# A change to a kernel

A Trainium2 kernel in raw Bass. Each change is traced through the code before it is run; then its result is given, and at the end why.

## The inputs

The reference program's inputs, by name, type and shape:

~~~text
L0_attn_x: float32 [4, 1024, 128]
L0_attn_ln1_w: float32 [128]
L0_attn_ln1_b: float32 [128]
L0_attn_ln2_w: float32 [128]
L0_attn_ln2_b: float32 [128]
L0_attn_time_decay: float32 [128]
L0_attn_time_first: float32 [128]
L0_attn_tmk: float32 [128]
L0_attn_tmv: float32 [128]
L0_attn_tmr: float32 [128]
L0_attn_att_kw: float32 [128, 128]
L0_attn_att_vw: float32 [128, 128]
L0_attn_att_rw: float32 [128, 128]
L0_attn_att_ow: float32 [128, 128]
L0_attn_f_tmk: float32 [128]
L0_attn_f_tmr: float32 [128]
L0_attn_f_kw: float32 [512, 128]
L0_attn_f_rw: float32 [128, 128]
L0_attn_f_vw: float32 [128, 512]
L0_ffn_Wr: float32 [8, 128]
L0_ffn_W1: float32 [8, 512, 128]
L0_ffn_b1: float32 [8, 512]
L0_ffn_W2: float32 [8, 128, 512]
L0_ffn_b2: float32 [8, 128]
~~~

## The kernel

This version passes the check below. Parts that the changes do not touch are left out, as marked.

~~~python
import numpy as np
import concourse.bass as bass
from concourse import mybir
from contextlib import ExitStack
P = 128
BATCH, TIME, CH = 4, 1024, 128
TOK = 512
NT = TOK // P
CHUNKS = BATCH * TIME // TOK
PAIR = TIME // TOK
EXP = 8
HID = 512
HC = HID // P
EPS = 1e-5
NEG_BIG = -1e38
MASKED = -3e38
(LN1_W, LN1_B, LN2_W, LN2_B, DECAY, FIRST, TMK, TMV, TMR, F_TMK, F_TMR) = range(11)
VECTORS = 11
PROJ = ("k", "v", "r", "o", "fr")
PAIRS = HC // 2
CUT = 3
BY_VECTOR = [[True, True], [True, True], [True, False], [True, False], [True, False], [True, False],
             [True, True], [True, True]]
VECTOR_PAIRS = sum(map(sum, BY_VECTOR))
def pair_count(e, j):
    flat = [v for row in BY_VECTOR for v in row]
    n = e * PAIRS + j
    return sum(v == flat[n] for v in flat[:n + 1])
EVENTS = dict(
    up_done=EXP * HC, y_done=EXP, k_ps=1, v_ps=1, r_ps=1, xnT_ps=1, zT_ps=1, logit_ps=1, wT_ps=1,
    o_ps=1, h2T_ps=1, fr_ps=1, fk_ps=HC, fv_ps=1, fin_ps=1,
    gelu_done=EXP * HC, k_sb=1, v_sb=1, h1_ready=1, exp_done=1, rt_ready=1, ed_ready=1, wT_sb=1,
    h2_ready=1, th_ready=1, x_hi_ready=1, act_hi=EXP * PAIRS - VECTOR_PAIRS, relu_done=HC, kk_ready=HC,
    y_taken=EXP, xsplit=1, dve_lo=VECTOR_PAIRS, stat1=1, norm1=1, mix1=1, args_ready=1, logit_sb=1, ed_arg=1, w_ready=1,
    rw_ready=1, bb_ready=1, x1_ready=1, stat2=1, norm2=1, mix2=1, fin_ready=1, out_ready=1,
    moe_added=EXP - 1, rstd1=1, rstd2=1, n2_ready=1, den_ready=1, xs_ready=1,
    pool_hi=VECTOR_PAIRS, pool_lo=EXP * PAIRS - VECTOR_PAIRS,
    x_loaded=16, w_stored=16, w_spread_a=16, w_spread_b=16, out_stored=16,
)
AHEAD = dict(
    tensor=("fin_ps", "fk_ps", "fv_ps", "o_ps"), vector=("fin_ready", "mix2", "out_ready"),
    gpsimd=("moe_added",), sync=("out_stored",),
)
def build(nc, x, vec, projs, fk, fv, wr, w1, b1, w2, b2, out):
    f32, f32r = mybir.dt.float32, mybir.dt.float32r
    ALU, ACT, AX = mybir.AluOpType, mybir.ActivationFunctionType, mybir.AxisListType
    ctx = ExitStack()
    with ctx:
        def sb(name, shape, dt=f32):
            return ctx.enter_context(nc.sbuf_tensor(name, shape, dt))
        def sem(name):
            return ctx.enter_context(nc.semaphore(name))
# ... lines 53 to 58 left out
        wr_hi, wr_lo = sb("wr_hi", [P, EXP], f32r), sb("wr_lo", [P, EXP], f32r)
# ... lines 60 to 63 left out
        ident = sb("ident", [P, P])
# ... lines 65 to 80 left out
        eq2, tie2 = sb("eq2", [P, NT, EXP]), sb("tie2", [P, NT, EXP])
        pick1, pick2 = sb("pick1", [P, NT, EXP]), sb("pick2", [P, NT, EXP])
        m1, m2 = sb("m1", [P, NT]), sb("m2", [P, NT])
        f1, f2 = sb("f1", [P, NT]), sb("f2", [P, NT])
        gap, ed = sb("gap", [P, NT]), sb("ed", [P, NT])
        dn, g1, g2 = sb("dn", [P, NT]), sb("g1", [P, NT]), sb("g2", [P, NT])
        wa, wb = sb("wa", [P, NT, EXP]), sb("wb", [P, NT, EXP])
        w_tok = sb("w_tok", [P, NT, EXP])
        wT = sb("wT", [EXP, TOK])
        w_bc = sb("w_bc", [P, EXP, TOK])
        x_hi = [sb(f"x_hi{i}", [P, TOK], f32r) for i in range(2)]
        x_lo = [sb(f"x_lo{i}", [P, TOK], f32r) for i in range(2)]
        h1 = [sb(f"h1_{i}", [P, 1 + TOK]) for i in range(2)]
        h2 = [sb(f"h2_{i}", [P, 1 + TOK]) for i in range(2)]
        dif = sb("dif", [P, TOK])
        xk, xv, xr = (sb(n, [P, TOK]) for n in ("xk", "xv", "xr"))
        kT, vT = sb("kT", [P, TOK]), sb("vT", [P, TOK])
        rt = kT
        pp, aa, bb = (sb(n, [P, 1 + TOK]) for n in ("pp", "aa", "bb"))
        ex = sb("ex", [P, 4, TOK])
        E1B, E2B, E1, E2 = range(4)
        n2, num, den, rw = (sb(n, [P, TOK]) for n in ("n2", "num", "den", "rw"))
        e2v, th, fin, pm = rw, n2, num, den
        xk2, xr2 = den, rw
        kk = ex
        g_raw = sb("g_raw", [P, HC, TOK])
        g_hi, g_lo = sb("g_hi", [P, 2, HC, TOK], f32r), sb("g_lo", [P, 2, HC, TOK], f32r)
# ... lines 108 to 110 left out
        def bank(name):
            return ctx.enter_context(nc.psum_tensor(name, [P, TOK], f32))
        H = [bank(f"ps_h{i}") for i in range(3)]
        Y = bank("ps_y")
        A = [bank(f"ps_a{i}") for i in range(4)]
        FK_BANKS = (2, 3, 1, 2)
        w_dram = nc.dram_tensor("w_scratch", [CHUNKS, EXP, TOK], f32, kind="Internal").ap()
        x_t = x.rearrange("(q n p) c -> q p n c", n=NT, p=P)
        out_t = out.rearrange("(q n p) c -> q p n c", n=NT, p=P)
        S = {name: sem(name) for name in EVENTS}
        vec_in, wr_in, late_in = sem("vec_in"), sem("wr_in"), sem("late_in")
        const_ready, dve_const, negw_ready = sem("const_ready"), sem("dve_const"), sem("negw_ready")
        wr_rounded, wr_split = sem("wr_rounded"), sem("wr_split")
        UNITS = 2 * EXP
        unit_in = [sem(f"unit_in{u}") for u in range(UNITS)]
        roundings = sem("roundings")
        unit_rounded, unit_split = sem("unit_rounded"), sem("unit_split")
        def unit_raw(u):
            return ex[:, u % 12, :] if u % 12 < 4 else w_bc[:, u - 4, :]
        def unit_part(u, w1_part, w2_part):
            return (w2_part if u % 2 else w1_part)[:, u // 2, :]
        dve_step, pool_step, act_step = sem("dve_step"), sem("pool_step"), sem("act_step")
        def until(eng, name, b, off, k):
            n = EVENTS[name]
            least = n * off + k
            ahead = n if any(name in names for names in AHEAD.values()) else 0
            if isinstance(b, int):
                if PAIR * n * b + least > 0:
                    eng.wait_ge(S[name], PAIR * n * b + least + ahead)
            else:
                assert least + ahead > 0, (name, off, k)
                eng.wait_ge(S[name], b * (PAIR * n) + (least + ahead))
        def signal_ahead(eng, which):
            for name in AHEAD[which]:
                eng.sem_inc(S[name], EVENTS[name])
        half_step = [0]
        def steps(eng, own):
            count = [0]
            def step(ins):
                count[0] += 1
                ins.then_inc(own, 1)
                return count[0]
            def after(n):
                if n:
                    eng.wait_ge(own, n)
            def restart():
                if count[0]:
                    eng.wait_ge(own, count[0])
                    eng.sem_clear(own)
                    count[0] = 0
                    half_step[0] = 0
            return step, after, restart
        def schedule(eng, slot, restart=None):
            for e in range(CUT):
                slot(0, 0, e)
            if restart:
                restart()
            with eng.Fori(0, CHUNKS // PAIR - 1) as b:
                for off, es in ((0, range(CUT, EXP)), (1, range(EXP)), (2, range(CUT))):
                    for e in es:
                        slot(b, off, e)
                if restart:
                    restart()
            last = CHUNKS // PAIR - 1
            for off, es in ((0, range(CUT, EXP)), (1, range(EXP))):
                for e in es:
                    slot(last, off, e)
        def has(b, off):
            return not isinstance(b, int) or 0 <= PAIR * b + off < CHUNKS
        def bcast(t):
            return t[:].rearrange("p (n o) -> p n o", o=1).to_broadcast([P, NT, EXP])
        block = ctx.enter_context(nc.Block())
        @block.sync
        def _(sp):
# ... lines 185 to 188 left out
            def load_unit(u):
                sp.dma_start(unit_raw(u), unit_part(u, w1, w2)).then_inc(unit_in[u], 16)
            def spread(q, half):
                name = ("w_spread_a", "w_spread_b")[half]
                until(sp, "y_taken", 0, q - 1, EXP // 2 * (half + 1))
                es = slice(half * EXP // 2, (half + 1) * EXP // 2)
                sp.dma_start(w_bc[:, es, :], w_dram[q:q + 1, es, :].to_broadcast([P, EXP // 2, TOK]))\
                  .then_inc(S[name], 16)
            def keep_w(q):
                until(sp, "wT_sb", 0, q, 1)
                sp.dma_start(w_dram[q], wT[:]).then_inc(S["w_stored"], 16)
                until(sp, "w_stored", 0, q, 16)
            def load(q):
                until(sp, "xs_ready", 0, q - 2, 1)
                until(sp, "x_loaded", 0, q - 1, 16)
                sp.dma_start(x_tok[q % 2][:], x_t[q]).then_inc(S["x_loaded"], 16)
            def store(q):
                until(sp, "out_ready", 0, q, 1)
                sp.dma_start(out_t[q], xs_tok[:]).then_inc(S["out_stored"], 16)
# ... lines 208 to 236 left out
        def _(pe):
            def split_mm(dst, w_h, w_l, a_h, a_l):
                nc.tensor.matmul(dst, w_h, a_h, start=True, stop=False)
                nc.tensor.matmul(dst, w_h, a_l, start=False, stop=False)
                return nc.tensor.matmul(dst, w_l, a_h, start=False, stop=True)
            def up(b, off, e):
                for m in range(HC):
                    i = HC * e + m
                    if i == 0:
                        until(pe, "xsplit", b, off, 1)
                    if i >= 3:
                        until(pe, "gelu_done", b, off, i - 2)
                    else:
                        until(pe, "gelu_done", b, off - 1, (31, 32, 30)[i])
                    cols = slice(m * P, (m + 1) * P)
                    split_mm(H[i % 3][:], w1_hi[:, e, cols], w1_lo[:, e, cols], x_hi[off % 2][:],
                             x_lo[off % 2][:]).then_inc(S["up_done"], 1)
            def down(b, off, e):
                until(pe, "y_taken", b, off, e)
                for m in range(HC):
                    if m % 2 == 0:
                        j = m // 2
                        until(pe, "dve_lo" if BY_VECTOR[e][j] else "pool_lo", b, off, pair_count(e, j))
                    w_h, w_l = (t[:, e, m * P:(m + 1) * P] for t in (w2_hi, w2_lo))
                    nc.tensor.matmul(Y[:], w_h, g_hi[:, e % 2, m, :], start=(m == 0), stop=False)
                    nc.tensor.matmul(Y[:], w_h, g_lo[:, e % 2, m, :], start=False, stop=False)
                    last = nc.tensor.matmul(Y[:], w_l, g_hi[:, e % 2, m, :], start=False, stop=(m == HC - 1))
                last.then_inc(S["y_done"], 1)
            def turn(dst, src, name):
                for n in range(NT):
                    last = nc.tensor.transpose(dst[:, n * P:(n + 1) * P], src(n), ident[:])
                last.then_inc(S[name], 1)
            def front(b, off):
                until(pe, "norm1", b, off, 1)
                until(pe, "relu_done", b, off - 2, HC)
                turn(A[2], lambda n: xn_tok[off % 2][:, n, :], "xnT_ps")
                turn(A[3], lambda n: z_tok[:, n, :], "zT_ps")
            def router(b, off):
                until(pe, "xsplit", b, off, 1)
                until(pe, "out_ready", b, off - 2, 1)
                for n in range(NT):
                    cols = slice(n * P, (n + 1) * P)
                    last = split_mm(A[1][:, n * EXP:(n + 1) * EXP], x_hi[off % 2][:, cols], x_lo[off % 2][:, cols],
                                    wr_hi[:], wr_lo[:])
                last.then_inc(S["logit_ps"], 1)
            def turn_w(b, off):
                until(pe, "w_ready", b, off, 1)
                for n in range(NT):
                    last = nc.tensor.transpose(A[1][0:EXP, n * P:(n + 1) * P], w_tok[:, n, :], ident[:])
                last.then_inc(S["wT_ps"], 1)
            def channel_out(b, off):
                until(pe, *(("v_sb", b, off + 1, 1) if has(b, off + 1) else ("relu_done", b, off, HC - 1)))
                for j in range(HC):
                    until(pe, "kk_ready", b, off, j + 1)
                    last = nc.tensor.matmul(A[1][:], fv_sb[:, j, :], kk[:, j, :], start=(j == 0), stop=(j == HC - 1))
                last.then_inc(S["fv_ps"], 1)
            def finish_turn(b, off):
                until(pe, "fin_ready", b, off, 1)
                turn(A[1], lambda n: fin[:, n * P:(n + 1) * P], "fin_ps")
            def slot(b, off, e):
                first = isinstance(b, int) and PAIR * b + off == 0
                if first:
                    pe.wait_ge(unit_split, 2 * (e + 1) + 1)
                if e + 1 < EXP:
                    up(b, off, e + 1)
                elif has(b, off + 1):
                    up(b, off + 1, 0)
                if e == 0:
                    if first:
                        pe.wait_ge(late_in, 16 * 3)
                    until(pe, "mix1", b, off, 1)
                    until(pe, "th_ready", b, off - 1, 1)
                    nc.tensor.matmul(A[0][:], proj_sb[:, 0, :], xk[:], start=True, stop=True).then_inc(S["k_ps"], 1)
                    until(pe, "relu_done", b, off - 1, HC - 1)
                    nc.tensor.matmul(A[1][:], proj_sb[:, 1, :], xv[:], start=True, stop=True).then_inc(S["v_ps"], 1)
                if e == 2 and not first:
                    finish_turn(b, off - 1)
                if e == 6:
                    until(pe, "norm2", b, off, 1)
                    until(pe, *(("h1_ready", b, off + 1, 1) if has(b, off + 1)
                                else ("relu_done", b, off - 1, HC)))
                    turn(A[3], lambda n: z2_tok[:, n, :], "h2T_ps")
                if e == 7:
                    until(pe, "mix2", b, off, 1)
                    until(pe, "x1_ready", b, off, 1)
                    nc.tensor.matmul(A[0][:], proj_sb[:, 4, :], xr2[:], start=True, stop=True).then_inc(S["fr_ps"], 1)
                    for j in range(HC):
                        if j == 0:
                            until(pe, *(("xsplit", b, off + 1, 1) if has(b, off + 1)
                                        else ("relu_done", b, off - 1, HC)))
                        if j == 1:
                            until(pe, "h2_ready", b, off, 1)
                        if j == 2:
                            until(pe, *(("wT_sb", b, off + 1, 1) if has(b, off + 1)
                                        else ("out_ready", b, off - 1, 1)))
                        if j == 3:
                            until(pe, "relu_done", b, off, 1)
                        nc.tensor.matmul(A[FK_BANKS[j]][:], fk_sb[:, j * P:(j + 1) * P], xk2[:],
                                         start=True, stop=True).then_inc(S["fk_ps"], 1)
                if first:
                    pe.wait_ge(unit_split, 2 * e + 2)
                down(b, off, e)
                if e == 0 and not first:
                    channel_out(b, off - 1)
                if e == 1:
                    until(pe, "k_sb", b, off, 1)
                    nc.tensor.matmul(A[0][:], proj_sb[:, 2, :], xr[:], start=True, stop=True).then_inc(S["r_ps"], 1)
                    if has(b, off + 1):
                        front(b, off + 1)
                if e == 3 and has(b, off + 1):
                    router(b, off + 1)
                if e == 4:
                    until(pe, "rw_ready", b, off, 1)
                    for n in range(NT):
                        last = nc.tensor.matmul(A[0][:, n * P:(n + 1) * P], rw[:, n * P:(n + 1) * P], proj_sb[:, 3, :],
                                                start=True, stop=True)
                    last.then_inc(S["o_ps"], 1)
                if e == 6 and has(b, off + 1):
                    turn_w(b, off + 1)
                if first and e == CUT - 1:
                    pe.wait_ge(unit_split, UNITS)
            signal_ahead(pe, "tensor")
            pe.wait_ge(const_ready, 2)
            front(0, 0)
            pe.wait_ge(unit_split, 1)
            up(0, 0, 0)
            pe.wait_ge(wr_split, 1)
            router(0, 0)
            turn_w(0, 0)
            schedule(pe, slot)
            last = CHUNKS // PAIR - 1
            channel_out(last, 1)
            finish_turn(last, 1)
        @block.scalar
        def _(act):
            act.dma_start(proj_sb[:], projs).then_inc(late_in, 16)
            act.dma_start(fk_sb[:], fk).then_inc(late_in, 16)
            act.dma_start(fv_sb[:], fv).then_inc(late_in, 16)
            def gelu(b, off, e):
                def round_pair(j):
                    until(act, "gelu_done", b, off, HC * e + 2 * j + 2)
                    until(act, "y_done", b, off, e - 1)
                    nc.scalar.activation(g_hi[:, e % 2, 2 * j:2 * j + 2, :], g_raw[:, 2 * j:2 * j + 2, :], ACT.Copy)\
                      .then_inc(S["act_hi"], 1)
                for m in range(HC):
                    i = HC * e + m
                    if m % 2 == 0:
                        before, j = (e - 1) % EXP, m // 2
                        until(act, "dve_lo" if BY_VECTOR[before][j] else "pool_lo", b, off if e else off - 1,
                              pair_count(before, j))
                    until(act, "up_done", b, off, i + 1)
                    nc.scalar.activation(g_raw[:, m, :], H[i % 3][:], ACT.Gelu,
                                         bias=b1_sb[:, e, m:m + 1]).then_inc(S["gelu_done"], 1)
                    if m == 2 and not BY_VECTOR[e][0]:
                        round_pair(0)
                if not BY_VECTOR[e][1]:
                    round_pair(1)
            def scaled(b, off, h, src, w_col, b_col, name, freed):
                until(act, freed, b, off - 1, 1)
                if off % 2 == 1:
                    until(act, name, b, off - 1, 1)
                    nc.scalar.activation(h[1][:, 0:1], h[0][:, TOK:TOK + 1], ACT.Copy)
                nc.scalar.activation(h[off % 2][:, 1:1 + TOK], src, ACT.Identity, bias=vec_sb[:, b_col:b_col + 1],
                                     scale=vec_sb[:, w_col:w_col + 1]).then_inc(S[name], 1)
            def front(b, off):
                until(act, "xnT_ps", b, off, 1)
                until(act, "up_done", b, off - 2, EXP * HC)
                nc.scalar.activation(x_hi[off % 2][:], A[2][:], ACT.Copy).then_inc(S["x_hi_ready"], 1)
                until(act, "zT_ps", b, off, 1)
                scaled(b, off, h1, A[3][:], LN1_W, LN1_B, "h1_ready", "mix1")
            def take_w(b, off):
                until(act, "wT_ps", b, off, 1)
                until(act, "w_stored", b, off - 1, 16)
                nc.scalar.activation(wT[:], A[1][0:EXP, :], ACT.Copy).then_inc(S["wT_sb"], 1)
            def slot(b, off, e):
                if e + 1 < EXP:
                    gelu(b, off, e + 1)
                elif has(b, off + 1):
                    gelu(b, off + 1, 0)
                if e == 0:
                    until(act, "k_ps", b, off, 1)
                    until(act, "rw_ready", b, off - 1, 1)
                    nc.scalar.activation(kT[:], A[0][:], ACT.Copy).then_inc(S["k_sb"], 1)
                    until(act, "v_ps", b, off, 1)
                    nc.scalar.activation(vT[:], A[1][:], ACT.Copy).then_inc(S["v_sb"], 1)
                if e == 1:
                    until(act, "args_ready", b, off, 1)
                    nc.scalar.activation(ex[:], ex[:], ACT.Exp).then_inc(S["exp_done"], 1)
                if e == 2:
                    until(act, "r_ps", b, off, 1)
                    until(act, "args_ready", b, off, 1)
                    nc.scalar.activation(rt[:], A[0][:], ACT.Tanh, scale=0.5).then_inc(S["rt_ready"], 1)
                    if has(b, off + 1):
                        front(b, off + 1)
                if e == 6:
                    until(act, "h2T_ps", b, off, 1)
                    scaled(b, off, h2, A[3][:], LN2_W, LN2_B, "h2_ready", "mix2")
                if e == 7:
                    if has(b, off + 1):
                        take_w(b, off + 1)
                    until(act, "fr_ps", b, off, 1)
                    nc.scalar.activation(th[:], A[0][:], ACT.Tanh, scale=0.5).then_inc(S["th_ready"], 1)
                    until(act, "fv_ps", b, off - 1, 1)
                    for j in range(HC + 1):
                        if j < HC:
                            until(act, "fk_ps", b, off, j + 1)
                            nc.scalar.activation(kk[:, j, :], A[FK_BANKS[j]][:], ACT.Relu)\
                              .then_inc(S["relu_done"], 1)
                        if j > 0:
                            until(act, "relu_done", b, off, j)
                            nc.scalar.activation(kk[:, j - 1, :], kk[:, j - 1, :], ACT.Square)\
                              .then_inc(S["kk_ready"], 1)
            act.wait_ge(vec_in, 16 * 3)
            nc.scalar.activation(negw[:], vec_sb[:, DECAY:DECAY + 1], ACT.Exp).then_inc(act_step, 1)
            act.wait_ge(act_step, 1)
            nc.scalar.activation(negw[:], negw[:], ACT.Copy, scale=-1.0).then_inc(negw_ready, 1)
            act.wait_ge(dve_const, 2)
            front(0, 0)
            gelu(0, 0, 0)
            take_w(0, 0)
            schedule(act, slot)
        @block.vector
        def _(dve):
            V = nc.vector
            step, after, restart = steps(dve, dve_step)
            def stats(src, bn, mv, ve, name):
                for n in range(NT):
                    t = step(V.bn_stats(bn[:, n, :], src[:, n, :]))
                for n in range(NT):
                    after(t - NT + 1 + n)
                    u = step(V.bn_aggr(mv[:, n, :], bn[:, n, :]))
                after(u)
                V.tensor_scalar(ve[:].rearrange("p (n o) -> p n o", o=1), mv[:, :, 1:2], EPS, None, ALU.add)\
                 .then_inc(S[name], 1)
            def normalize(dst, src, mv, r):
                for n in range(NT):
                    last = V.tensor_scalar(dst[:, n, :], src[:, n, :], mv[:, n, 0:1], r[:, n:n + 1],
                                           ALU.subtract, ALU.mult)
                return last
            def front_stats(b, off):
                until(dve, "x_loaded", b, off, 16)
                stats(x_tok[off % 2], bn1, mv1, ve1, "stat1")
            def front_norm(b, off):
                until(dve, "rstd1", b, off, 1)
                until(dve, "h2T_ps", b, off - 2, 1)
                until(dve, "zT_ps", b, off - 1, 1)
                normalize(xn_tok[off % 2], x_tok[off % 2], mv1, ra)
                normalize(z_tok, x_tok[off % 2], mv1, rz).then_inc(S["norm1"], 1)
            def split_x(b, off):
                until(dve, "x_hi_ready", b, off, 1)
                V.tensor_tensor(x_lo[off % 2][:], A[2][:], x_hi[off % 2][:].bitcast(f32), ALU.subtract)\
                 .then_inc(S["xsplit"], 1)
            def split_g(b, off, e, j):
                if not BY_VECTOR[e][j]:
                    return
                until(dve, "pool_hi", b, off, pair_count(e, j))
                part = slice(2 * j, 2 * j + 2)
                V.tensor_tensor(g_lo[:, e % 2, part, :], g_raw[:, part, :], g_hi[:, e % 2, part, :].bitcast(f32),
                                ALU.subtract).then_inc(S["dve_lo"], 1)
            def mixes(h, diff, outs, name):
                now, before = h[:, 1:1 + TOK], h[:, 0:TOK]
                after(step(V.tensor_tensor(diff[:], now, before, ALU.subtract)))
                for dst, mu in outs:
                    last = V.scalar_tensor_tensor(out=dst[:], in0=diff[:], scalar=vec_sb[:, mu:mu + 1], in1=before,
                                                  op0=ALU.mult, op1=ALU.add)
                last.then_inc(S[name], 1)
            def mix1(b, off):
                until(dve, "h1_ready", b, off, 1)
                until(dve, "r_ps", b, off - 1, 1)
                until(dve, "mix2", b, off - 1, 1)
                mixes(h1[off % 2], dif, ((xk, TMK), (xv, TMV), (xr, TMR)), "mix1")
            def first_best(src, peak, same, tie_, f, pick):
                after(step(V.tensor_reduce(out=peak[:], in_=src[:], op=ALU.max, axis=AX.X)))
                after(step(V.tensor_tensor(same[:], src[:], bcast(peak), ALU.is_equal)))
                after(step(V.tensor_tensor(tie_[:], same[:], rank[:].rearrange("p (o e) -> p o e", o=1)
                                           .to_broadcast([P, NT, EXP]), ALU.mult)))
                after(step(V.tensor_reduce(out=f[:], in_=tie_[:], op=ALU.max, axis=AX.X)))
                after(step(V.tensor_tensor(pick[:], tie_[:], bcast(f), ALU.is_equal)))
            def choose(b, off):
                until(dve, "logit_ps", b, off, 1)
                V.tensor_copy(lg[:].rearrange("p n e -> p (n e)"), A[1][:, 0:NT * EXP]).then_inc(S["logit_sb"], 1)
                until(dve, "logit_sb", b, off, 1)
                first_best(lg, m1, eq, tie, f1, pick1)
                after(step(V.scalar_tensor_tensor(out=lg2[:], in0=pick1[:], scalar=MASKED, in1=lg[:],
                                                  op0=ALU.mult, op1=ALU.add)))
            def choose_second(b, off):
                first_best(lg2, m2, eq2, tie2, f2, pick2)
                V.tensor_tensor(gap[:], m2[:], m1[:], ALU.subtract).then_inc(S["ed_arg"], 1)
            def weigh(b, off):
                until(dve, "ed_ready", b, off, 1)
                after(step(V.tensor_scalar(dn[:], ed[:], 1.0, None, ALU.add)))
                after(step(V.reciprocal(g1[:], dn[:])))
                t = step(V.tensor_tensor(g2[:], ed[:], g1[:], ALU.mult))
                u = step(V.tensor_tensor(wa[:], pick1[:], bcast(g1), ALU.mult))
                after(t)
                v = step(V.tensor_tensor(wb[:], pick2[:], bcast(g2), ALU.mult))
                after(v)
                until(dve, "wT_ps", b, off - 1, 1)
                V.tensor_tensor(w_tok[:], wa[:], wb[:], ALU.add).then_inc(S["w_ready"], 1)
            def state_max(b, off):
                until(dve, "k_sb", b, off, 1)
                until(dve, "rw_ready", b, off - 1, 1)
                for t, start in ((pp, NEG_BIG), (aa, 0.0), (bb, 0.0)):
                    s = step(V.tensor_copy(t[:, 0:1], t[:, TOK:TOK + 1]) if off % 2 else V.memset(t[:, 0:1], start))
                after(s)
                half_step[0] = step(V.tensor_tensor_scan(
                    pp[:, 1:1 + TOK], negw[:, 0:1].to_broadcast([P, TOK]), kT[:], pp[:, 0:1], ALU.add, ALU.max))
            def state_args(b, off):
                before, now = pp[:, 0:TOK], pp[:, 1:1 + TOK]
                u = vec_sb[:, FIRST:FIRST + 1]
                until(dve, "fk_ps", b, off - 1, HC)
                after(half_step[0])
                m = step(V.scalar_tensor_tensor(out=pm[:], in0=kT[:], scalar=u, in1=before, op0=ALU.add, op1=ALU.max))
                until(dve, "fv_ps", b, off - 1, 1)
                V.scalar_tensor_tensor(out=ex[:, E1B, :], in0=before, scalar=negw[:, 0:1], in1=now,
                                       op0=ALU.add, op1=ALU.subtract)
                V.tensor_tensor(ex[:, E2B, :], kT[:], now, ALU.subtract)
                after(m)
                V.tensor_tensor(ex[:, E1, :], before, pm[:], ALU.subtract)
                V.scalar_tensor_tensor(out=ex[:, E2, :], in0=kT[:], scalar=u, in1=pm[:],
                                       op0=ALU.add, op1=ALU.subtract).then_inc(S["args_ready"], 1)
            def scan_weights(b, off):
                until(dve, "exp_done", b, off, 1)
                until(dve, "v_sb", b, off, 1)
                until(dve, "fr_ps", b, off - 1, 1)
                V.tensor_tensor_scan(bb[:, 1:1 + TOK], ex[:, E1B, :], ex[:, E2B, :], bb[:, 0:1],
                                     ALU.mult, ALU.add).then_inc(S["bb_ready"], 1)
                half_step[0] = step(V.tensor_tensor(e2v[:], ex[:, E2B, :], vT[:], ALU.mult))
            def scan_values(b, off):
                after(half_step[0])
                after(step(V.tensor_tensor_scan(aa[:, 1:1 + TOK], ex[:, E1B, :], e2v[:], aa[:, 0:1],
                                                ALU.mult, ALU.add)))
                until(dve, "fin_ps", b, off - 1, 1)
                half_step[0] = step(V.tensor_tensor(num[:], ex[:, E1, :], aa[:, 0:TOK], ALU.mult))
            HALVES = (slice(0, TOK // 2), slice(TOK // 2, TOK))
            def receptance(b, off):
                until(dve, "rt_ready", b, off, 1)
                until(dve, "n2_ready", b, off, 1)
                after(half_step[0])
                t = step(V.tensor_tensor(num[:], num[:], n2[:], ALU.add))
                until(dve, "den_ready", b, off, 1)
                step(V.reciprocal(den[:, HALVES[0]], den[:, HALVES[0]]))
                after(t)
                half_step[0] = step(V.scalar_tensor_tensor(out=num[:], in0=rt[:], scalar=1.0, in1=num[:],
                                                           op0=ALU.add, op1=ALU.mult))
            def receptance_rest(b, off):
                t = step(V.reciprocal(den[:, HALVES[1]], den[:, HALVES[1]]))
                after(t)
                V.scalar_tensor_tensor(out=rw[:], in0=num[:], scalar=0.5, in1=den[:], op0=ALU.mult, op1=ALU.mult)\
                 .then_inc(S["rw_ready"], 1)
            def take_y(b, off, e):
                if e % (EXP // 2) == 0:
                    until(dve, ("w_spread_a", "w_spread_b")[e // (EXP // 2)], b, off, 16)
                if e == 0:
                    until(dve, "fin_ready", b, off - 2, 1)
                until(dve, "y_done", b, off, e + 1)
                if e == 2:
                    until(dve, "moe_added", b, off - 1, EXP - 1)
# ... lines 595 to 597 left out
                V.scalar_tensor_tensor(out=dst, in0=Y[:], scalar=b2_sb[:, e:e + 1], in1=w_bc[:, e, :],
                                       op0=ALU.add, op1=ALU.mult).then_inc(S["y_taken"], 1)
            def finish_gate(b, off):
                until(dve, "fv_ps", b, off, 1)
                until(dve, "th_ready", b, off, 1)
                after(step(V.scalar_tensor_tensor(out=gated[:], in0=th[:], scalar=1.0, in1=A[1][:],
                                                  op0=ALU.add, op1=ALU.mult)))
                until(dve, "moe_added", b, off, EXP - 1)
                until(dve, "rw_ready", b, off, 1)
                V.scalar_tensor_tensor(out=fin[:], in0=gated[:], scalar=0.5, in1=moe[:, off % 2, :],
                                       op0=ALU.mult, op1=ALU.add).then_inc(S["fin_ready"], 1)
            def finish_out(b, off):
                until(dve, "fin_ps", b, off, 1)
                until(dve, "xs_ready", b, off, 1)
                V.tensor_tensor(xs_tok[:].rearrange("p n c -> p (n c)"), A[1][:],
                                xs_tok[:].rearrange("p n c -> p (n c)"), ALU.add).then_inc(S["out_ready"], 1)
            def slot(b, off, e):
                first = isinstance(b, int) and PAIR * b + off == 0
                ahead = has(b, off + 1)
                nxt = (b, off, e + 1) if e + 1 < EXP else (b, off + 1, 0) if ahead else None
                if e == 0 and ahead:
                    front_stats(b, off + 1)
                if e == 1:
                    state_args(b, off)
                if e == 3:
                    receptance(b, off)
                if e == 4:
                    receptance_rest(b, off)
                if e == 5:
                    until(dve, "o_ps", b, off, 1)
                    V.tensor_tensor(x1_tok[:].rearrange("p n c -> p (n c)"), A[0][:],
                                    xn_tok[off % 2][:].rearrange("p n c -> p (n c)"), ALU.add).then_inc(S["x1_ready"], 1)
                    until(dve, "x1_ready", b, off, 1)
                    stats(x1_tok, bn2, mv2, ve2, "stat2")
                if e == 6 and ahead:
                    weigh(b, off + 1)
                if e == 7 and ahead:
                    mix1(b, off + 1)
                if nxt:
                    split_g(*nxt, 0)
                if e == 2 and not first:
                    finish_out(b, off - 1)
                if e == 3 and ahead:
                    split_x(b, off + 1)
                if nxt:
                    split_g(*nxt, 1)
                if e == 0:
                    state_max(b, off)
                    if ahead:
                        front_norm(b, off + 1)
                if e == 1 and not first:
                    finish_gate(b, off - 1)
                if e == 2:
                    scan_weights(b, off)
                    scan_values(b, off)
                if e == 3:
                    pass
                if e == 4 and ahead:
                    choose(b, off + 1)
                    choose_second(b, off + 1)
                if e == 5:
                    until(dve, "rstd2", b, off, 1)
                    if ahead:
                        until(dve, "zT_ps", b, off + 1, 1)
                    normalize(z2_tok, x1_tok, mv2, r2).then_inc(S["norm2"], 1)
                if e == 6:
                    until(dve, "h2_ready", b, off, 1)
                    until(dve, "mix1", b, off, 1)
                    mixes(h2[off % 2], dif, ((xr2, F_TMR), (xk2, F_TMK)), "mix2")
                take_y(b, off, e)
            def split_unit(u):
                dve.wait_ge(unit_rounded, u + 1)
                V.tensor_tensor(unit_part(u, w1_lo, w2_lo), unit_raw(u), unit_part(u, w1_hi, w2_hi).bitcast(f32),
                                ALU.subtract).then_inc(unit_split, 1)
# ... lines 672 to 675 left out
            dve.wait_ge(wr_rounded, 1)
            V.tensor_tensor(wr_lo[:], wr_sb[:], wr_hi[:].bitcast(f32), ALU.subtract).then_inc(wr_split, 1)
            front_norm(0, 0)
            split_unit(0)
# ... lines 680 to 701 left out
        def _(pool):
            G = nc.gpsimd
            step, after, restart = steps(pool, pool_step)
            def add_y(b, off, e):
                until(pool, "y_taken", b, off, e + 1)
                if e > 1:
                    until(pool, "moe_added", b, off, e - 1)
                acc = moe[:, off % 2, :]
                G.tensor_tensor(acc, acc, y_w[:, e % 2, :], ALU.add)\
                 .then_inc(S["moe_added"], 1)
            def roots1(b, off):
                until(pool, "stat1", b, off, 1)
                until(pool, "norm1", b, off - 1, 1)
                var = mv1[:, :, 1:2].rearrange("p n o -> p (n o)")
                after(step(G.tensor_tensor(ra[:], ve1[:], neg_half[:], ALU.pow)))
                after(step(G.tensor_tensor(rb[:], ra[:], ra[:], ALU.mult)))
                after(step(G.tensor_tensor(rb[:], rb[:], var, ALU.mult)))
                after(step(G.tensor_scalar(rb[:], rb[:], EPS, None, ALU.add)))
                after(step(G.tensor_tensor(rb[:], rb[:], neg_half[:], ALU.pow)))
                G.tensor_tensor(rz[:], ra[:], rb[:], ALU.mult).then_inc(S["rstd1"], 1)
            def round_g(b, off, e, j):
                part = slice(2 * j, 2 * j + 2)
                if BY_VECTOR[e][j]:
                    until(pool, "gelu_done", b, off, HC * e + 2 * j + 2)
                    until(pool, "y_done", b, off, e - 1)
                    pool.sem_inc(roundings, 1)
                    G.tensor_scalar(g_hi[:, e % 2, part, :], g_raw[:, part, :], 1.0, 0.0, ALU.mult, ALU.add)\
                     .then_inc(S["pool_hi"], 1)
                else:
                    until(pool, "act_hi", b, off, pair_count(e, j))
                    G.tensor_tensor(g_lo[:, e % 2, part, :], g_raw[:, part, :], g_hi[:, e % 2, part, :].bitcast(f32),
                                    ALU.subtract).then_inc(S["pool_lo"], 1)
            def exp_gap(b, off):
                until(pool, "ed_arg", b, off, 1)
                G.tensor_tensor(ed[:], euler[:], gap[:], ALU.pow).then_inc(S["ed_ready"], 1)
            def slot(b, off, e):
                nxt = (b, off, e + 1) if e + 1 < EXP else (b, off + 1, 0) if has(b, off + 1) else None
                if nxt:
                    round_g(*nxt, 0)
                if e >= 2:
                    add_y(b, off, e - 1)
                elif e == 0 and not (isinstance(b, int) and PAIR * b + off == 0):
                    add_y(b, off - 1, EXP - 1)
                if e == 3:
                    until(pool, "bb_ready", b, off, 1)
                    after(step(G.tensor_tensor(den[:], ex[:, E1, :], bb[:, 0:TOK], ALU.mult)))
                    G.tensor_tensor(den[:], den[:], ex[:, E2, :], ALU.add).then_inc(S["den_ready"], 1)
                if nxt:
                    round_g(*nxt, 1)
                if e == 0 and has(b, off + 1):
                    roots1(b, off + 1)
                if e == 2:
                    until(pool, "exp_done", b, off, 1)
                    until(pool, "v_sb", b, off, 1)
                    until(pool, "fin_ready", b, off - 1, 1)
                    G.tensor_tensor(n2[:], ex[:, E2, :], vT[:], ALU.mult).then_inc(S["n2_ready"], 1)
                if e == 4 and has(b, off + 1):
                    exp_gap(b, off + 1)
                if e == 5:
                    until(pool, "stat2", b, off, 1)
                    G.tensor_tensor(r2[:], ve2[:], neg_half[:], ALU.pow).then_inc(S["rstd2"], 1)
                    until(pool, "out_stored", b, off - 1, 16)
                    G.tensor_tensor(xs_tok[:], x_tok[off % 2][:], x1_tok[:], ALU.add).then_inc(S["xs_ready"], 1)
            signal_ahead(pool, "gpsimd")
            step(G.memset(neg_half[:], -0.5))
            step(G.memset(euler[:], float(np.e)))
            step(G.memset(ident[:], 0.0))
            after(step(G.memset(rank[:], 0.0)))
            G.affine_select(out=ident[:], in_=ident[:], compare_op=ALU.not_equal, fill=1.0, base=0,
                            pattern=[[-1, P]], channel_multiplier=1).then_inc(const_ready, 1)
            for e in range(EXP):
                last = G.memset(rank[:, e:e + 1], float(EXP - e))
            last.then_inc(const_ready, 1)
            pool.wait_ge(wr_in, 16)
            G.tensor_scalar(wr_hi[:], wr_sb[:], 1.0, 0.0, ALU.mult, ALU.add).then_inc(wr_rounded, 1)
            roots1(0, 0)
            for u in range(UNITS):
                if u == 4:
                    exp_gap(0, 0)
                    round_g(0, 0, 0, 0)
                    round_g(0, 0, 0, 1)
                pool.wait_ge(unit_in[u], 16)
                G.tensor_scalar(unit_part(u, w1_hi, w2_hi), unit_raw(u), 1.0, 0.0, ALU.mult, ALU.add)\
                 .then_inc(unit_rounded, 1)
            schedule(pool, slot, restart)
            add_y(CHUNKS // PAIR - 1, 1, EXP - 1)
def kernel(L0_attn_x, L0_attn_ln1_w, L0_attn_ln1_b, L0_attn_ln2_w, L0_attn_ln2_b, L0_attn_time_decay,
# ... lines 789 to 793 left out
    def lay(a):
        return np.ascontiguousarray(a)
# ... lines 796 to 812 left out
    args = [nc.dram_tensor(n, v.shape, mybir.dt.from_np(v.dtype), kind="ExternalInput").ap() for n, v in arrays.items()]
    out = nc.dram_tensor("out", (BATCH * TIME, CH), mybir.dt.float32, kind="ExternalOutput").ap()
# ... lines 815 to 818 left out
~~~

## The check

Each version is built for the chip and then run in the instruction-level simulator with its race detector on. The run must end, and the outputs must be finite and agree with the reference within bounds. A version can fail by a data race, a semaphore race, a deadlock, NaN or inf, wrong values, a read of memory that it has not written, or a refusal by the build. The simulator fills memory that was never written with NaN and refuses most reads of bytes that still belong to an earlier tile.

## Change 1, to the kernel above

~~~diff
--- before.py
+++ after.py
@@ -19,17 +19,17 @@
 PROJ = ("k", "v", "r", "o", "fr")
 PAIRS = HC // 2
 CUT = 3
-BY_VECTOR = [[True, True], [True, True], [True, False], [True, False], [True, False], [True, False],
-             [True, True], [True, True]]
+BY_VECTOR = [[True, True], [True, True], [True, False], [True, False], [True, True], [True, False],
+             [True, False], [True, True]]
 VECTOR_PAIRS = sum(map(sum, BY_VECTOR))
 def pair_count(e, j):
     flat = [v for row in BY_VECTOR for v in row]
     n = e * PAIRS + j
     return sum(v == flat[n] for v in flat[:n + 1])
 EVENTS = dict(
-    up_done=EXP * HC, y_done=EXP, k_ps=1, v_ps=1, r_ps=1, xnT_ps=1, zT_ps=1, logit_ps=1, wT_ps=1,
+    up_done=EXP * HC, y_done=EXP, k_ps=1, v_ps=1, r_ps=1, xnT_ps=1, zT_ps=1, router_ps=1, logit_ps=1, wT_ps=1,
     o_ps=1, h2T_ps=1, fr_ps=1, fk_ps=HC, fv_ps=1, fin_ps=1,
-    gelu_done=EXP * HC, k_sb=1, v_sb=1, h1_ready=1, exp_done=1, rt_ready=1, ed_ready=1, wT_sb=1,
+    gelu_done=EXP * HC, k_sb=1, v_sb=1, h1_ready=1, logitT_sb=1, exp_done=1, rt_ready=1, ed_ready=1, wT_sb=1,
     h2_ready=1, th_ready=1, x_hi_ready=1, act_hi=EXP * PAIRS - VECTOR_PAIRS, relu_done=HC, kk_ready=HC,
     y_taken=EXP, xsplit=1, dve_lo=VECTOR_PAIRS, stat1=1, norm1=1, mix1=1, args_ready=1, logit_sb=1, ed_arg=1, w_ready=1,
     rw_ready=1, bb_ready=1, x1_ready=1, stat2=1, norm2=1, mix2=1, fin_ready=1, out_ready=1,
@@ -87,6 +87,7 @@
         wa, wb = sb("wa", [P, NT, EXP]), sb("wb", [P, NT, EXP])
         w_tok = sb("w_tok", [P, NT, EXP])
         wT = sb("wT", [EXP, TOK])
+        logitT = wT
         w_bc = sb("w_bc", [P, EXP, TOK])
         x_hi = [sb(f"x_hi{i}", [P, TOK], f32r) for i in range(2)]
         x_lo = [sb(f"x_lo{i}", [P, TOK], f32r) for i in range(2)]
@@ -274,10 +275,13 @@
             def router(b, off):
                 until(pe, "xsplit", b, off, 1)
                 until(pe, "out_ready", b, off - 2, 1)
+                split_mm(A[1][0:EXP, :], wr_hi[:], wr_lo[:], x_hi[off % 2][:], x_lo[off % 2][:])\
+                    .then_inc(S["router_ps"], 1)
+            def turn_logits(b, off):
+                until(pe, "logitT_sb", b, off, 1)
                 for n in range(NT):
-                    cols = slice(n * P, (n + 1) * P)
-                    last = split_mm(A[1][:, n * EXP:(n + 1) * EXP], x_hi[off % 2][:, cols], x_lo[off % 2][:, cols],
-                                    wr_hi[:], wr_lo[:])
+                    last = nc.tensor.transpose(A[1][:, n * EXP:(n + 1) * EXP], logitT[:, n * P:(n + 1) * P],
+                                               ident[0:EXP, 0:EXP])
                 last.then_inc(S["logit_ps"], 1)
             def turn_w(b, off):
                 until(pe, "w_ready", b, off, 1)
@@ -311,6 +315,8 @@
                     nc.tensor.matmul(A[1][:], proj_sb[:, 1, :], xv[:], start=True, stop=True).then_inc(S["v_ps"], 1)
                 if e == 2 and not first:
                     finish_turn(b, off - 1)
+                if e == 4 and has(b, off + 1):
+                    router(b, off + 1)
                 if e == 6:
                     until(pe, "norm2", b, off, 1)
                     until(pe, *(("h1_ready", b, off + 1, 1) if has(b, off + 1)
@@ -343,9 +349,9 @@
                     nc.tensor.matmul(A[0][:], proj_sb[:, 2, :], xr[:], start=True, stop=True).then_inc(S["r_ps"], 1)
                     if has(b, off + 1):
                         front(b, off + 1)
-                if e == 3 and has(b, off + 1):
-                    router(b, off + 1)
                 if e == 4:
+                    if has(b, off + 1):
+                        turn_logits(b, off + 1)
                     until(pe, "rw_ready", b, off, 1)
                     for n in range(NT):
                         last = nc.tensor.matmul(A[0][:, n * P:(n + 1) * P], rw[:, n * P:(n + 1) * P], proj_sb[:, 3, :],
@@ -362,6 +368,7 @@
             up(0, 0, 0)
             pe.wait_ge(wr_split, 1)
             router(0, 0)
+            turn_logits(0, 0)
             turn_w(0, 0)
             schedule(pe, slot)
             last = CHUNKS // PAIR - 1
@@ -404,9 +411,12 @@
                 nc.scalar.activation(x_hi[off % 2][:], A[2][:], ACT.Copy).then_inc(S["x_hi_ready"], 1)
                 until(act, "zT_ps", b, off, 1)
                 scaled(b, off, h1, A[3][:], LN1_W, LN1_B, "h1_ready", "mix1")
+            def take_logits(b, off):
+                until(act, "router_ps", b, off, 1)
+                until(act, "w_stored", b, off - 1, 16)
+                nc.scalar.activation(logitT[:], A[1][0:EXP, :], ACT.Copy).then_inc(S["logitT_sb"], 1)
             def take_w(b, off):
                 until(act, "wT_ps", b, off, 1)
-                until(act, "w_stored", b, off - 1, 16)
                 nc.scalar.activation(wT[:], A[1][0:EXP, :], ACT.Copy).then_inc(S["wT_sb"], 1)
             def slot(b, off, e):
                 if e + 1 < EXP:
@@ -428,6 +438,8 @@
                     nc.scalar.activation(rt[:], A[0][:], ACT.Tanh, scale=0.5).then_inc(S["rt_ready"], 1)
                     if has(b, off + 1):
                         front(b, off + 1)
+                if e == 4 and has(b, off + 1):
+                    take_logits(b, off + 1)
                 if e == 6:
                     until(act, "h2T_ps", b, off, 1)
                     scaled(b, off, h2, A[3][:], LN2_W, LN2_B, "h2_ready", "mix2")
@@ -452,6 +464,7 @@
             nc.scalar.activation(negw[:], negw[:], ACT.Copy, scale=-1.0).then_inc(negw_ready, 1)
             act.wait_ge(dve_const, 2)
             front(0, 0)
+            take_logits(0, 0)
             gelu(0, 0, 0)
             take_w(0, 0)
             schedule(act, slot)
@@ -573,12 +586,12 @@
                 until(dve, "rt_ready", b, off, 1)
                 until(dve, "n2_ready", b, off, 1)
                 after(half_step[0])
-                t = step(V.tensor_tensor(num[:], num[:], n2[:], ALU.add))
+                after(step(V.tensor_tensor(num[:], num[:], n2[:], ALU.add)))
+                half_step[0] = step(V.scalar_tensor_tensor(out=num[:], in0=rt[:], scalar=1.0, in1=num[:],
+                                                           op0=ALU.add, op1=ALU.mult))
+            def receptance_half(b, off):
                 until(dve, "den_ready", b, off, 1)
                 step(V.reciprocal(den[:, HALVES[0]], den[:, HALVES[0]]))
-                after(t)
-                half_step[0] = step(V.scalar_tensor_tensor(out=num[:], in0=rt[:], scalar=1.0, in1=num[:],
-                                                           op0=ALU.add, op1=ALU.mult))
             def receptance_rest(b, off):
                 t = step(V.reciprocal(den[:, HALVES[1]], den[:, HALVES[1]]))
                 after(t)
@@ -619,8 +632,8 @@
                     front_stats(b, off + 1)
                 if e == 1:
                     state_args(b, off)
-                if e == 3:
-                    receptance(b, off)
+                if e == 3 and ahead:
+                    split_x(b, off + 1)
                 if e == 4:
                     receptance_rest(b, off)
                 if e == 5:
@@ -637,8 +650,8 @@
                     split_g(*nxt, 0)
                 if e == 2 and not first:
                     finish_out(b, off - 1)
-                if e == 3 and ahead:
-                    split_x(b, off + 1)
+                if e == 3:
+                    receptance(b, off)
                 if nxt:
                     split_g(*nxt, 1)
                 if e == 0:
@@ -651,7 +664,7 @@
                     scan_weights(b, off)
                     scan_values(b, off)
                 if e == 3:
-                    pass
+                    receptance_half(b, off)
                 if e == 4 and ahead:
                     choose(b, off + 1)
                     choose_second(b, off + 1)
@@ -736,25 +749,27 @@
                 G.tensor_tensor(ed[:], euler[:], gap[:], ALU.pow).then_inc(S["ed_ready"], 1)
             def slot(b, off, e):
                 nxt = (b, off, e + 1) if e + 1 < EXP else (b, off + 1, 0) if has(b, off + 1) else None
-                if nxt:
-                    round_g(*nxt, 0)
-                if e >= 2:
-                    add_y(b, off, e - 1)
-                elif e == 0 and not (isinstance(b, int) and PAIR * b + off == 0):
-                    add_y(b, off - 1, EXP - 1)
-                if e == 3:
-                    until(pool, "bb_ready", b, off, 1)
-                    after(step(G.tensor_tensor(den[:], ex[:, E1, :], bb[:, 0:TOK], ALU.mult)))
-                    G.tensor_tensor(den[:], den[:], ex[:, E2, :], ALU.add).then_inc(S["den_ready"], 1)
-                if nxt:
-                    round_g(*nxt, 1)
-                if e == 0 and has(b, off + 1):
-                    roots1(b, off + 1)
                 if e == 2:
                     until(pool, "exp_done", b, off, 1)
                     until(pool, "v_sb", b, off, 1)
                     until(pool, "fin_ready", b, off - 1, 1)
                     G.tensor_tensor(n2[:], ex[:, E2, :], vT[:], ALU.mult).then_inc(S["n2_ready"], 1)
+                if nxt:
+                    round_g(*nxt, 0)
+                if e == 3:
+                    until(pool, "bb_ready", b, off, 1)
+                    after(step(G.tensor_tensor(den[:], ex[:, E1, :], bb[:, 0:TOK], ALU.mult)))
+                    G.tensor_tensor(den[:], den[:], ex[:, E2, :], ALU.add).then_inc(S["den_ready"], 1)
+                elif e >= 2:
+                    add_y(b, off, e - 1)
+                elif e == 0 and not (isinstance(b, int) and PAIR * b + off == 0):
+                    add_y(b, off - 1, EXP - 1)
+                if nxt:
+                    round_g(*nxt, 1)
+                if e == 3:
+                    add_y(b, off, e - 1)
+                if e == 0 and has(b, off + 1):
+                    roots1(b, off + 1)
                 if e == 4 and has(b, off + 1):
                     exp_gap(b, off + 1)
                 if e == 5:
~~~

### Trace

1. Hunks in order.
 - `BY_VECTOR`: row 4 becomes [True, True], row 6 becomes [True, False].
 - `EVENTS`: new `router_ps=1` and `logitT_sb=1`.
 - `logitT = wT`: a second name for the [8, 512] SBUF tensor.
 - PE `router`: one `split_mm` into `A[1][0:EXP, :]`, signalling `router_ps`. New `turn_logits`: four transposes of `logitT` into `A[1][:, 0:32]`, signalling `logit_ps`.
 - PE `slot`: `router` moves from after `down` at e=3 to before `down` at e=4. `turn_logits` follows `down` at e=4.
 - PE prologue: `turn_logits(0, 0)` between `router` and `turn_w`.
 - ACT: new `take_logits` (A[1] to `logitT`, with the `w_stored` wait). `take_w` loses that wait. Slot 4 calls `take_logits`.
 - ACT prologue: `take_logits(0, 0)` between `front(0, 0)` and `gelu(0, 0, 0)`.
 - DVE: `receptance` loses the `den_ready` wait and the first reciprocal, which become `receptance_half`. `split_x` and `receptance` change places at e=3.
 - Pool `slot`: `n2` goes to the front of e=2; at e=3 `den` comes before `add_y`.

2. `BY_VECTOR` counts. The row sums before are 2+2+1+1+1+1+2+2 = 12, and after 2+2+1+1+2+1+1+2 = 12. `VECTOR_PAIRS` stays 12 and `act_hi`/`pool_lo` stay 4. `pair_count` is computed from the table by every user, and `round_g`, `split_g`, `round_pair` and `down` all branch on it. Consistent.

3. New operands. `split_mm(A[1][0:EXP, :], wr_hi[:], wr_lo[:], x_hi.., x_lo..)` has a stationary [128, 8], a moving [128, 512] and an output of 8 partitions by 512 fp32 = 2048 bytes, which is one bank, the limit the Trainium skill's PSUM page sets for a matmul. `transpose(A[1][:, n*8:(n+1)*8], logitT[:, n*P:(n+1)*P], ident[0:EXP, 0:EXP])` has input [8, 128], identity [8, 8] and output [128, 8]. The shapes agree, and `lg` reads the same 32 columns in the same layout as before.

4. Do the `until` arguments build? `take_logits(0, 0)` calls `w_stored` with off-1 = -1: 16·(-1)+16 = 0, b is an int, so no wait is issued. In the loop the smallest call is off+1 = 1: `router_ps` least = 2, `w_stored` least = 16, `logitT_sb` least = 2. All positive.

5. The `logitT`/`wT` sharing. The write in `take_logits(off)` must follow the DMA of chunk off-1, and `until(act, "w_stored", b, off - 1, 16)` supplies that. `take_w(off)` comes later on ACT. It overwrites bytes that `turn_logits` read; the chain is `logit_ps` → `choose` → `weigh` → `w_ready` → `turn_w` → `wT_ps` → `take_w`. The moved wait is covered.

6. Bank A[1] in the steady state. `router(off+1)` waits `out_ready` of off-1, so `finish_out` has read the bank. `take_logits` waits `router_ps`, `turn_logits` waits `logitT_sb`, `choose` waits `logit_ps`, and `turn_w` waits `w_ready`. Each handover of the bank between engines carries a wait.

7. Steady-state slot 4, any cycle? PE: `up(5)`, `router(off+1)`, `down(4)`, `turn_logits(off+1)`. ACT: `gelu(5)`, then `take_logits(off+1)`. `up(5)` covers i = 20..23 and waits `gelu_done` up to 21; `gelu` for i = 20 is the first activation of `gelu(5)`, ahead of `take_logits` on ACT. `gelu(5)` needs the pairs of e=4 split, and DVE and Pool do those in slot 3. `router` needs `xsplit`, which DVE gives at the start of slot 3. `down(4)` waits `y_taken` 4, from slot 3. Nothing in the steady state turns back.

8. DVE slot 3 and Pool slots 2 and 3. `receptance` needs `n2_ready` (Pool, start of slot 2) and `rt_ready` (ACT slot 2). Pool's `n2` waits `fin_ready` of off-1, given by DVE at the end of slot 1, whose `moe_added` comes from Pool in slot 0. `den` waits `bb_ready` from DVE slot 2. `receptance_half` still waits `den_ready` before touching `den`, and `receptance_rest` waits on its own later step count, which covers the earlier ones. These moves hold.

9. The prologue, where the same calls stand in another order. PE:
 `front(0, 0)`, `pe.wait_ge(unit_split, 1)`, `up(0, 0, 0)`, `pe.wait_ge(wr_split, 1)`, `router(0, 0)`, `turn_logits(0, 0)`.
 ACT: `front(0, 0)`, `take_logits(0, 0)`, `gelu(0, 0, 0)`.
 Can `up(0, 0, 0)` finish before any gelu? By hand, HC = 4:
 - m=0, i=0: waits `xsplit` 1; `gelu_done` off-1: 32·(-1)+31 = -1, no wait. Writes H[0].
 - m=1, i=1: -32+32 = 0, no wait. Writes H[1].
 - m=2, i=2: -32+30 = -2, no wait. Writes H[2].
 - m=3, i=3: the branch `if i >= 3: until(pe, "gelu_done", b, off, i - 2)` gives least = 1, so PE waits for `gelu_done` >= 1 before reusing H[0].

10. Who raises `gelu_done` to 1? The printed code has one increment, `.then_inc(S["gelu_done"], 1)` inside `gelu` on ACT. The name is not in `AHEAD`, so `signal_ahead` does not pre-increment it. The first such activation is in `gelu(0, 0, 0)`, which on ACT stands behind `take_logits(0, 0)`.

11. What does `take_logits(0, 0)` wait for? `until(act, "router_ps", b, off, 1)` gives 0+1 = 1, a real wait. `router_ps` is incremented only by the last matmul of `router`, and PE issues `router(0, 0)` after `up(0, 0, 0)`. Each engine runs its own instruction stream, and PE's stream is stopped at the wait of m=3. The queue's early pull of weight loads does not carry a matmul past it, since the skill's TensorE page keeps matmuls in program order.

12. Cycle: PE holds at `gelu_done` >= 1, before `router`; ACT holds at `router_ps` >= 1, before `gelu`. No timing removes it. The old ACT prologue ran `gelu(0, 0, 0)` directly after `front(0, 0)`, so the first gelu freed H[0].

13. Could something else fail earlier? Before the stop, ACT has run the `negw` activations and `front(0, 0)`, and PE has run `front(0, 0)` and three groups of `up`, none of them altered. DVE can give `xsplit` from what both blocked engines did before they stop, then stalls at the logits. The left-out DVE and sync lines are not changed by the diff. The operands of step 3 give the build no visible reason to refuse.

14. Weighing: the table, the buffer sharing, the bank order and the moved work in slots 2 to 4 all close. The prologue cycle of steps 9 to 12 is certain on every schedule, comes in the first few instructions, and precedes any new access to A[1] or `logitT`. The forecast is a deadlock between PE and ACT before the first chunk starts.

Verdict before the run: it deadlocks (chance of passing: 2 in 100).

### Result

The version deadlocked.

~~~text
DeadlockException: Deadlock detected!
simulate(): machine quiescent with 31 timeline(s) still parked — deadlock:
  core 0 I-1713: parked on SemWait { wait: SyncWait { sync_type: semaphore, id: 107, ant_name: Some("router_ps"), wait_mode: sem_ge_imm, wait_value: Some(1), wait_reg: None }, receive_overhead_ns: 8 }
  core 0 I-199: parked on SemWait { wait: SyncWait { sync_type: semaphore, id: 116, ant_name: Some("gelu_done"), wait_mode: sem_ge_imm, wait_value: Some(1), wait_reg: None }, receive_overhead_ns: 29 }
[cut]
~~~

## Trying a fix

Steps 9 to 12 found this fault. I-1713, at `router_ps` >= 1, is ACT in `take_logits(0, 0)`; I-199, at `gelu_done` >= 1, is PE at m=3 of `up(0, 0, 0)`. The rest is cut. The repair must put `gelu(0, 0, 0)` before `take_logits(0, 0)`.

~~~diff
--- before.py
+++ after.py
@@ -465,6 +465,6 @@
             act.wait_ge(dve_const, 2)
             front(0, 0)
+            gelu(0, 0, 0)
             take_logits(0, 0)
-            gelu(0, 0, 0)
             take_w(0, 0)
             schedule(act, slot)
~~~

The first gelu waits only for `up_done` 1, so `gelu_done` reaches 1, PE finishes `up(0, 0, 0)` and issues `router`, and ACT then meets `router_ps`. `take_logits` still precedes `take_w`, and every count stays the same. Steps 5 to 8 hold for the loop. The remaining risk is a fault this early stop hid: the left-out DVE prologue, values from the transposed router, or the moved work in slots 2 to 4. A pass is likely. Chance of passing: 88 in 100.

The patched version passed the check.

The pass confirms that the order `gelu(0, 0, 0)`, then `take_logits(0, 0)`, cures the deadlock in the simulator; the patched version was not run on a chip. It gives up only the prologue's early copy of the logits, now behind four gelus. The cause's "must put" is too strong: by the printed code, PE's `router(0, 0)` could instead stand before `up(0, 0, 0)`, after its `wr_split` wait.

## Why change 1 failed

The deciding rule is in the code: a wait must not stand before the work that leads to its own increment. ACT formerly ran `gelu(0, 0, 0)` straight after `front(0, 0)` and met the router's chain only in `take_w`. The Trainium skill's big-picture page gives each engine its own stream, and neither wait can be met while the other stands, so a chip would hang too (not run).

The trace in hindsight. Steps 9 to 12 decided it, and they hold.

The counts hold on recounting: 12 vector pairs before and after, waits of -1, 0 and -2 skipped for i = 0 to 2, and 1 for i = 3.

Step 13's remark that DVE stalls at the logits leans partly on left-out DVE prologue lines; nothing rests on it. The patched version keeps the steady-state moves of steps 5 to 8 unaltered, so its pass supports their closing in the simulator. It does not settle them on a chip.

To carry over. When a change puts a new consumer ahead of older work on one engine, check that its producer on the other engine does not stand behind a wait which that older work must satisfy. Trace the prologue apart from the loop, since its call order can differ.
